# A change to a kernel

A Trainium2 kernel in Tile for eight cores. Each change is traced through the code before it is run; then its result is given, and at the end why.

## The reference

~~~python
import numpy as np
import jax
import jax.numpy as jnp
def _softmax(x, axis=-1):
    return jax.nn.softmax(x, axis=axis)
def _gelu(x):
    return jax.nn.gelu(x, approximate=True)
def _silu(x):
    return jax.nn.silu(x)
def _sigmoid(x):
    return jax.nn.sigmoid(x)
def _layernorm(x, axis=-1, eps=1e-05):
    m = jnp.mean(x, axis=axis, keepdims=True)
    v = jnp.var(x, axis=axis, keepdims=True)
    return (x - m) / jnp.sqrt(v + eps)
def _scatter_add(tgt, idx, src, axis=0):
    return tgt.at[idx].add(src)
def _segment_sum(src, seg, n):
    return jax.ops.segment_sum(src, seg, n)
kernel_name = 'mk_adj_preln_d2_adj_r2_3fe8db'
def setup_float32(seed: int=0):
    np.random.seed(seed)
    _w = jnp.asarray
    def _rec_inputs():
        import jax
        import jax.numpy as jnp
        _gk = jax.random.key(0)
        x = -0.0005207 + 1.001 * jax.random.normal(jax.random.fold_in(_gk, 1), (4096, 128), jnp.float32)
        _w = (1.0 + jnp.arange(4096, dtype=jnp.float32)) ** (-0.5)
        _w = _w / _w.mean()
        _pij = jnp.clip(0.000976562 * _w[:, None] * _w[None, :], 0.0, 1.0)
        _a = jax.random.uniform(jax.random.fold_in(_gk, 2), (4096, 4096)) < _pij
        _a = jnp.logical_or(_a, jnp.eye(4096, dtype=bool))
        _af = _a.astype(jnp.float32)
        _af = _af * jax.random.uniform(jax.random.fold_in(_gk, 3), (4096, 4096), jnp.float32, 0.05, 1)
        adj = _af
        return (x, adj)
    x, adj = _rec_inputs()
    def _L0_gnn_setup():
        import jax, jax.numpy as jnp
        import numpy as np
        N, DIM = (8192, 128)
        def _gru_cell(x, h, W_ih, W_hh, b_ih, b_hh):
            gi = x @ W_ih.T + b_ih
            gh = h @ W_hh.T + b_hh
            i_r, i_z, i_n = jnp.split(gi, 3, axis=-1)
            h_r, h_z, h_n = jnp.split(gh, 3, axis=-1)
            r = jax.nn.sigmoid(i_r + h_r)
            z = jax.nn.sigmoid(i_z + h_z)
            n = jnp.tanh(i_n + r * h_n)
            return (1.0 - z) * n + z * h
        key = jax.random.key(0)
        ks = jax.random.split(key, 8)
        states = jax.random.normal(ks[0], (N, DIM), dtype=jnp.float32)
        adj = jax.random.uniform(ks[1], (N, N), dtype=jnp.float32)
        s = 1.0 / np.sqrt(DIM)
        W_msg = jax.random.uniform(ks[2], (DIM, DIM), minval=-s, maxval=s, dtype=jnp.float32)
        b_msg = jax.random.uniform(ks[3], (DIM,), minval=-s, maxval=s, dtype=jnp.float32)
        W_ih = jax.random.uniform(ks[4], (3 * DIM, DIM), minval=-s, maxval=s, dtype=jnp.float32)
        W_hh = jax.random.uniform(ks[5], (3 * DIM, DIM), minval=-s, maxval=s, dtype=jnp.float32)
        b_ih = jax.random.uniform(ks[6], (3 * DIM,), minval=-s, maxval=s, dtype=jnp.float32)
        b_hh = jax.random.uniform(ks[7], (3 * DIM,), minval=-s, maxval=s, dtype=jnp.float32)
        return {'states': states, 'adj': adj, 'W_msg': W_msg, 'b_msg': b_msg, 'W_ih': W_ih, 'W_hh': W_hh, 'b_ih': b_ih, 'b_hh': b_hh}
    _L0_gnn_all = _L0_gnn_setup()
    _L0_gnn_in = {k: v for k, v in _L0_gnn_all.items() if k in ('W_msg', 'b_msg', 'W_ih', 'W_hh', 'b_ih', 'b_hh')}
    del _L0_gnn_all
    def _L1_gnn_setup():
        import jax, jax.numpy as jnp
        import numpy as np
        N = 4096
        D = 128
        EPS = 1e-07
        NEG = -1000000000.0
        key = jax.random.key(0)
        kx, ka, kb = jax.random.split(key, 3)
        x = jax.random.normal(kx, (N, D), dtype=jnp.float32)
        adj = jax.random.randint(ka, (N, N), 0, 2).astype(jnp.float32)
        adj = adj.at[jnp.arange(N), jnp.arange(N)].set(1.0)
        beta = jax.random.uniform(kb, (1,), dtype=jnp.float32)
        return {'x': x, 'adj': adj, 'beta': beta}
    _L1_gnn_all = _L1_gnn_setup()
    _L1_gnn_in = {k: v for k, v in _L1_gnn_all.items() if k in ('beta',)}
    del _L1_gnn_all
    return {'x': x, 'adj': adj, 'L0_gnn_W_msg': _L0_gnn_in['W_msg'], 'L0_gnn_b_msg': _L0_gnn_in['b_msg'], 'L0_gnn_W_ih': _L0_gnn_in['W_ih'], 'L0_gnn_W_hh': _L0_gnn_in['W_hh'], 'L0_gnn_b_ih': _L0_gnn_in['b_ih'], 'L0_gnn_b_hh': _L0_gnn_in['b_hh'], 'L1_gnn_beta': _L1_gnn_in['beta']}
def reference_float32(x, adj, L0_gnn_W_msg, L0_gnn_b_msg, L0_gnn_W_ih, L0_gnn_W_hh, L0_gnn_b_ih, L0_gnn_b_hh, L1_gnn_beta):
    import jax
    import jax.numpy as jnp
    def _L0_gnn_ref(states, adj, W_msg, b_msg, W_ih, W_hh, b_ih, b_hh):
        import jax, jax.numpy as jnp
        import numpy as np
        N, DIM = (8192, 128)
        def _gru_cell(x, h, W_ih, W_hh, b_ih, b_hh):
            gi = x @ W_ih.T + b_ih
            gh = h @ W_hh.T + b_hh
            i_r, i_z, i_n = jnp.split(gi, 3, axis=-1)
            h_r, h_z, h_n = jnp.split(gh, 3, axis=-1)
            r = jax.nn.sigmoid(i_r + h_r)
            z = jax.nn.sigmoid(i_z + h_z)
            n = jnp.tanh(i_n + r * h_n)
            return (1.0 - z) * n + z * h
        agg = adj @ states
        msg = jax.nn.relu(agg @ W_msg.T + b_msg)
        return _gru_cell(msg, states, W_ih, W_hh, b_ih, b_hh)
    def _L1_gnn_ref(x, adj, beta):
        import jax, jax.numpy as jnp
        import numpy as np
        N = 4096
        D = 128
        EPS = 1e-07
        NEG = -1000000000.0
        norm2 = jnp.linalg.norm(x, axis=1, keepdims=True)
        cos = beta * (x @ x.T) / (norm2 @ norm2.T + EPS)
        masked = cos + (1.0 - adj) * NEG
        P = jax.nn.softmax(masked, axis=1)
        return P @ x
    h = jnp.maximum(_layernorm(x, axis=-1), 0.0)
    x = x + _L0_gnn_ref(h, adj, L0_gnn_W_msg, L0_gnn_b_msg, L0_gnn_W_ih, L0_gnn_W_hh, L0_gnn_b_ih, L0_gnn_b_hh)
    h = jnp.maximum(_layernorm(x, axis=-1), 0.0)
    x = x + _L1_gnn_ref(h, adj, L1_gnn_beta)
    return x
_drawn_inputs = setup_float32
def setup_float32(seed=0):
    import zlib
    import numpy as np
    out = dict(_drawn_inputs(seed))
    spreads = {}
    factors = {'L0_gnn_b_msg': 6.7, 'L0_gnn_b_ih': 2.681, 'L0_gnn_b_hh': 4.664}
    for name, (base, spread) in spreads.items():
        noise = np.random.default_rng([zlib.crc32(name.encode()), seed]).standard_normal(out[name].shape)
        drawn = base * np.exp(spread * noise) if base else spread * noise
        out[name] = jnp.asarray(drawn.astype(out[name].dtype))
    for name, factor in factors.items():
        out[name] = (out[name] * factor).astype(out[name].dtype)
    return out
def setup_inputs():
    return {k: jnp.asarray(v).astype(jnp.bfloat16) for k, v in setup_float32(0).items()}
def reference(**inputs):
    out = reference_float32(**{k: v.astype(jnp.float32) for k, v in inputs.items()})
    return jax.tree.map(lambda v: v.astype(jnp.bfloat16), out)
~~~

## The kernel

This version passes the check below.

~~~python
import re
import concourse.tile as tile
from concourse import mybir
BF = mybir.dt.bfloat16
F32 = mybir.dt.float32
ACTF = mybir.ActivationFunctionType
OP = mybir.AluOpType
ENG = mybir.EngineType
GROUPS = [list(range(8))]
CORES = ("core_a", "core_b", "hbm")
NEG = 1e9
N, D, T, R = 4096, 128, 4, 8
PW = 258
SAFE = 40.0
D_UNITS = [(0, 0), (0, 1), (1, 0), (1, 1), (1, 2), (3, 3)]
F_UNITS = [(0, 2), (0, 3), (1, 3), (2, 0), (2, 2), (2, 3), (3, 0), (3, 2)]
E_UNITS = [(t, q) for t in range(T) for q in range(T) if (t, q) not in D_UNITS + F_UNITS]
EF_UNITS = E_UNITS + F_UNITS
ORDER = """
    amax01 tr01@0 tr00@1 tr03@2 amax00 amax02 amax03 h_tr@3 amx0 tr02@4 ev03:ACT dg0:ACT ev02:ACT ev00:DVE xh
    ev01:DVE agg00@5 drow00 agg01 agg02 agg03 tr10@6 w_tr@2 tr11@1 aggc0:ACT h_cp w_cp amax11 ev10:DVE amb0@4 amax10
    agg10@0 msg0 tr13@3 ev11:ACT drow01 ambc0:DVE w_half amax13 relu0:ACT amax12 amx1 tr12@6 ev13:ACT gpre0 gate0
    dsub02:POOL tr20@2 rz0 ev12:ACT agg11 tr21@4 amax21 t1a0 w10:ACT v1a0 t1b0 nn0 ev20:ACT agg12 drow12 agg13
    wn0:POOL aggc1:ACT gpre1 v1b0:DVE amax22 msg1 amax23 dg1:DVE amax31 xn0:POOL ev21:ACT bst0 relu1:ACT tr22@1
    dsub03:POOL ev22:ACT tr23@5 bag0 gate1 amax20 agg20@3 amb1@6 pin00 uu0 sq0:ACT pwa0 agg21 rz1 ev23:ACT amax33
    pin10 agg22 tr32@2 w11:POOL amx2 pwb0 t1a1 agg23 drow11 v1a1 tr30@4 t1b1 n20:ACT nn1 v1b1:DVE tr31@0 ev32:DVE
    ambc1:ACT wn1:DVE amax30 xn1:POOL ntr0@1 aggc2:ACT msg2 gpre2 dg2:ACT bst1 ev30:ACT ncp0:DVE h20:POOL relu2:DVE
    snd0 bag1 tr33@5 gate2 pin01 ev31:ACT uu1 agg30@6 rz2 qcp0:DVE pwa1 ev33:ACT agg31 sq1:DVE pin11 w12:ACT t1a2
    v1a2 t1b2 pwb1 agg32 nn2 n21:ACT amb2@2 amax32 agg33 h21:DVE ntr1@1 wn2:DVE gpre3 amx3 v1b2:POOL xn2:DVE
    aggc3:ACT drow10 dg3:ACT ncp1:DVE bst2 snd1 ambc2:ACT bag2 msg3 pin02 oo0@4 relu3:ACT qcp1:ACT S001@3 uu2 pwa2
    sq2:DVE gate3 rz3 pin12 S000@0 amb3@5 t1a3 X001 oo1@1 S101@2 v1a3 w13:ACT pwb2 t1b3 ambc3:ACT S100@6 nn3 n22:DVE
    X000 ntr2@3 wn3:DVE O001 v1b3:POOL xn3:DVE h22:POOL S010@5 bst3 S110@0 ncp2:ACT qcp2:ACT snd2 bag3 pin03 uu3 X100
    S011@3 sq3:DVE pin13 X010 X101 S210@6 pwb3 dsub32:DVE X011 S111@5 O010 X110 O000 n23:DVE ntr3@2 dsub21:DVE pwa3
    S211@3 ncp3:ACT X210 S020@0 S121@2 S120@6 h23:POOL snd3 dsub13:DVE O011 qcp3:ACT X111 S311@5 drow33 X120
    dsub23:POOL O100 G020 dsub31:DVE X121 S021@6 dsub30:DVE X020 X311 O101 S031@2 G021 S331@0 X021 G031 S130@5 O110
    X211 S131@6 dsub22:POOL O120 X031 G130 S030@3 G131 X130 O020 X131 O111 S321@2 X331 G030 O121 O130 S300@5 dexp21
    O021 G321 G300 X030 S301@6 dsub20:POOL X300 G301 S310@0 O031 O131 S320@3 rc1 O030 S330@5 X301 fo1 S221@1 X310
    S200@6 so1 G320 X320 M210:POOL S230@0 rc0 fo0 X321 X330 G221 G200 O331 M211:POOL S220@4 O300 oo2@3 S201@2 G230
    so0 G220 dexp31 X221 X220 O330 O320 O301 wr1 X230 O321 O210 O211 G201 S231@5 X200 M310:DVE O220 G231 O221 O310
    M311:POOL O311 X201 X231 O230 O200 rc3 fo3 so3 O201 O231 rc2 fo2 so2 wr3
"""
def input_shard_spec():
    return {"x": (CORES, None), "adj": (CORES, None)}
class Plan:
    def __init__(self):
        self.items = {}
    def add(self, name, eng, dur, deps, fn=None, **kw):
        engs = eng if isinstance(eng, dict) else {eng: dur}
        self.items[name] = (next(iter(engs)), fn)
    def pool(self, name, bufs):
        pass
    def run(self):
        entries = [re.fullmatch(r"(\w+?)(?::([A-Z]+))?(?:@(\d))?", entry).groups() for entry in ORDER.split()]
        assert sorted(name for name, _, _ in entries) == sorted(n for n, (_, fn) in self.items.items() if fn)
        for name, eng, bank in entries:
            first, fn = self.items[name]
            self.bank = int(bank or 0)
            fn(eng or first)
def kernel(tc, ins, outs):
    nc = tc.nc
    out = outs[0]
    with (
        tc.sbuf_pool(name="const", bufs=1) as cp,
        tc.sbuf_pool(name="work", bufs=3) as wp,
        tc.sbuf_pool(name="prob", bufs=8) as pp,
        tc.psum_pool(name="pso", bufs=1) as po,
    ):
        hall = cp.tile([128, R, T * D], BF, name="hall")
        pieces = [cp.tile([128, R, PW], BF, name=f"piece{q}") for q in range(T)]
        oalls = [cp.tile([128, R, 2, D], BF, name=f"oall{q}") for q in range(T // 2)]
        banks = [po.tile([128, 512], F32, name=f"bank{k}") for k in range(7)]
        late = cp.tile([128, R, T * D], BF, name="late")
        with (
            tc.collective(replica_groups=GROUPS,
                          shared_outs=[hall[:]] + [p[:] for p in pieces] + [o[:] for o in oalls] + [late[:]],
                          sems=11) as cc,
        ):
          with tc.manual_schedule(engines={ENG.PE, ENG.DVE, ENG.Activation, ENG.Pool, ENG.SP}):
            def send_all(k, dst, src):
                inc = cc.remote_dma_broadcast_einops(dst, src, remote_sem=cc.sems[k], repeat="R p f -> S p R f")
                cc.wait_inc(cc.sems[k], inc, acquire=[dst])
            xt = cp.tile([128, T, D], BF, name="xt")
            nc.sync.dma_start(out=xt[:], in_=ins["x"].rearrange("(p t) d -> p t d", t=T))
            A = cp.tile([128, T, N], BF, name="A")
            adj_v = ins["adj"].rearrange("(p t) j -> t p j", t=T)
            def load_a(t, c):
                return nc.sync.dma_start(out=A[:, t, c * 2048:(c + 1) * 2048],
                                         in_=adj_v[t][:, c * 2048:(c + 1) * 2048])
            load_a(0, 0)
            load_a(0, 1)
            ones = cp.tile([128, 128], BF, name="ones")
            nc.vector.memset(ones[:], 1.0)
            wst = cp.tile([128, 7, 128], BF, name="wst")
            epst = cp.tile([128, 1], F32, name="epst")
            nc.vector.memset(epst[:], 1e-5)
            warm = cp.tile([128, 2], F32, name="warm")
            nc.scalar.activation(warm[:, 0:1], epst[:], ACTF.Sqrt)
            ident = cp.tile([128, 128], BF, name="ident")
            nc.gpsimd.memset(ident[:], 0.0)
            nc.gpsimd.affine_select(out=ident[:], in_=ident[:], compare_op=OP.not_equal, fill=1.0,
                                    base=0, pattern=[[-1, 128]], channel_multiplier=1)
            brow = cp.tile([128, 512], BF, name="brow")
            nc.vector.memset(brow[:], 0.0)
            bmc = cp.tile([128, 1], BF, name="bmc")
            beta = cp.tile([128, 1], BF, name="beta")
            nc.gpsimd.dma_start(out=brow[0:1, 0:384], in_=ins["L0_gnn_b_ih"][:].unsqueeze(0))
            nc.gpsimd.dma_start(out=brow[0:1, 384:512], in_=ins["L0_gnn_b_hh"][256:384].unsqueeze(0))
            nc.gpsimd.dma_start(out=brow[1:2, 0:256], in_=ins["L0_gnn_b_hh"][0:256].unsqueeze(0))
            nc.gpsimd.dma_start(out=bmc[:], in_=ins["L0_gnn_b_msg"][:].unsqueeze(1))
            nc.gpsimd.dma_start(out=beta[:], in_=ins["L1_gnn_beta"][:].unsqueeze(0).to_broadcast([128, 1]))
            mhalf = cp.tile([128, 4], F32, name="mhalf")
            nc.vector.memset(mhalf[:], -0.5)
            send = [cp.tile([128, PW], BF, name=f"send{t}") for t in range(T)]
            for _ in range(9):
                nc.tensor.matmul(banks[5][:], ones[:], ones[:].unsqueeze(1).to_broadcast([128, 4, 128]),
                                 start=True, stop=True)
            st = cp.tile([128, T, 6], F32, name="st")
            mv = cp.tile([128, T, 2], F32, name="mv")
            for t in range(T):
                nc.vector.bn_stats(st[:, t, :], xt[:, t, :])
            for t in range(T):
                nc.vector.bn_aggr(mv[:, t, :], st[:, t, :])
            sd = cp.tile([128, T], F32, name="sd")
            rstd = cp.tile([128, T], F32, name="rstd")
            nc.scalar.activation(sd[:], mv[:, :, 1], ACTF.Sqrt, bias=epst[:])
            xc = cp.tile([128, T, D], BF, name="xc")
            for t in (0, 1, 2):
                nc.vector.tensor_scalar(xc[:, t, :], xt[:, t, :], mv[:, t, 0:1], 0.0, op0=OP.subtract, op1=OP.max)
            nc.vector.reciprocal(rstd[:], sd[:])
            nc.vector.tensor_scalar(xc[:, 3, :], xt[:, 3, :], mv[:, 3, 0:1], 0.0, op0=OP.subtract, op1=OP.max)
            h = cp.tile([128, T, D], BF, name="h")
            nc.scalar.mul(h[:, 0, :], xc[:, 0, :], rstd[:, 0:1])
            nc.vector.tensor_scalar_mul(h[:, 1, :], xc[:, 1, :], rstd[:, 1:2])
            send_all(0, hall[:, :, 0:2 * D], h[:, 0:2, :].rearrange("p t d -> p (t d)"))
            nc.scalar.mul(h[:, 3, :], xc[:, 3, :], rstd[:, 3:4])
            last_h = nc.vector.tensor_scalar_mul(h[:, 2, :], xc[:, 2, :], rstd[:, 2:3])
            nc.scalar.activation(warm[:, 1:2], epst[:], ACTF.Tanh)
            send_all(10, hall[:, :, 2 * D:], h[:, 2:4, :].rearrange("p t d -> p (t d)"))
            for t in range(1, T):
                for c in range(2):
                    if (t, c) == (1, 1):
                        nc.sync.dma_start(out=wst[:, 0, :], in_=ins["L0_gnn_W_msg"][:, :])
                        nc.sync.dma_start(out=wst[:, 1:4, :], in_=ins["L0_gnn_W_ih"].rearrange("(p g) d -> p g d", g=3))
                        nc.sync.dma_start(out=wst[:, 4:7, :], in_=ins["L0_gnn_W_hh"].rearrange("(p g) d -> p g d", g=3))
                    ld = load_a(t, c)
                    tc.add_manual_dep(ld.ins, last_h.ins.name,
                                      mybir.DependencyInfo(mybir.DependencyClass.Sync, mybir.DependencyReason.DATA),
                                      reason="send first")
            for t in range(T):
                nc.gpsimd.memset(send[t][:, 128:130], 1.0)
            xh = cp.tile([128, T, D], F32, name="xh")
            wT = cp.tile([128, 7 * 128], BF, name="wT")
            bmf = cp.tile([128, 1], F32, name="bmf")
            bsc = cp.tile([128, 1], F32, name="bsc")
            sqb = cp.tile([128, 1], F32, name="sqb")
            flag = cp.tile([128, 1], mybir.dt.int32, name="flag")
            hT = cp.tile([128, T, 128], BF, name="hT")
            AT = cp.tile([128, T, T, R, 128], BF, name="AT")
            Av = A[:].rearrange("i t (r p q) -> i t r q p", r=R, q=T)
            x1 = cp.tile([128, T, D], F32, name="x1")
            qT = cp.tile([128, T, 128], BF, name="qT")
            am4 = cp.tile([128, T, 4], F32, name="am4")
            nam = cp.tile([128, T], F32, name="nam")
            Dr = cp.tile([128, len(D_UNITS), R, 128], BF, name="Dr")
            ET = cp.tile([128, len(EF_UNITS), R, 128], BF, name="ET")
            amB = cp.tile([128, T, 128], BF, name="amB")
            ob = cp.tile([128, T, D], BF, name="ob")
            rec = cp.tile([128, T], F32, name="rec")
            Ob = po.tile([128, 512], F32, name="Ob")
            O = [None, None, None, Ob[:, 0:129]]
            V = {}
            P = Plan()
            P.pool("tp", 4)
            P.pool("ch", 2)
            P.pool("P", 8)
            P.pool("EC", 3)
            P.pool("dT", 3)
            mm = lambda *a, **k: nc.tensor.matmul(*a, skip_group_check=True, **k)
            v, s, g_, pe = "DVE", "ACT", "POOL", "PE"
            def bank32():
                return banks[P.bank][:].rearrange("p (k i) -> p k i", k=4)
            def bank16():
                return banks[P.bank][:].bitcast(BF).rearrange("p (k i) -> p k i", k=8)
            def on(eng):
                return {v: nc.vector, g_: nc.gpsimd}[eng]
            def copy(eng, dst, src):
                if eng == v:
                    nc.vector.tensor_copy(dst, src)
                else:
                    nc.scalar.copy(dst, src)
            def w_tr(e):
                V["pw"] = bank16()
                for k in range(7):
                    nc.tensor.transpose(V["pw"][:, k, :], wst[:, k, :], ident[:])
            def w_cp(e):
                pw = V["pw"]
                copy(e, wT[:, 0:128], pw[:, 0, :])
                copy(e, wT[:, 128:512].rearrange("d (p g) -> d g p", g=3), pw[:, 1:4, :])
                copy(e, wT[:, 512:896].rearrange("d (p g) -> d g p", g=3), pw[:, 4:7, :])
            def w_half(e):
                nc.vector.tensor_scalar_mul(wT[:, 768:896], wT[:, 768:896], 0.5)
                nc.vector.tensor_scalar_mul(brow[0:1, 384:512], brow[0:1, 384:512], 0.5)
                nc.vector.tensor_scalar_mul(bsc[:], beta[:], 1.0 / NEG)
                nc.vector.tensor_mul(sqb[:], beta[:], beta[:])
                nc.vector.tensor_scalar(flag[:], sqb[:], SAFE * SAFE, None, op0=OP.is_gt)
                nc.vector.tensor_copy(bmf[:], bmc[:])
            def h_tr(e):
                V["ph"] = bank16()
                for t in range(T):
                    nc.tensor.transpose(V["ph"][:, t, :], h[:, t, :], ident[:])
            P.add("w_tr", pe, 0.46, [], w_tr, take="tp", release=11.1)
            P.add("w_cp", s, 0.9, ["w_tr"], w_cp, free=["w_tr"])
            P.add("w_half", v, 0.6, ["w_cp"], w_half, release=8.5)
            P.add("xh", v, 0.62, [], lambda e: nc.vector.scalar_tensor_tensor(
                xh[:], h[:], 0.5, xt[:], op0=OP.mult, op1=OP.add), release=5.2)
            P.add("h_tr", pe, 0.27, [], h_tr, take="tp", release=5.2)
            P.add("h_cp", v, 0.35, ["h_tr"], lambda e: copy(e, hT[:], V["ph"][:, 0:T, :]), free=["h_tr"])
            P.add("hall", "N0", 0.1, [], release=8.6)
            arrive = {(0, 0): 4.3, (0, 1): 5.6, (1, 0): 10.55, (1, 1): 12.9, (2, 0): 14.5, (2, 1): 16.1,
                      (3, 0): 17.7, (3, 1): 19.25}
            for (t, c), when in arrive.items():
                P.add(f"A{t}{c}", f"N{t}{c}", 0.1, [], release=when)
            def layer0(t):
                def tr(g):
                    def f(e):
                        ps = V["ps", t, g] = bank16()
                        for k in range(8):
                            nc.tensor.transpose(ps[:, k, :], Av[:, t, g * 2 + k % 2, k // 2, :], ident[:])
                    return f
                def ev(g):
                    return lambda e: copy(e, AT[:, t, :, g * 2:g * 2 + 2, :],
                                          V["ps", t, g][:].rearrange("p (q r) i -> p q r i", q=T))
                def agg(g):
                    def f(e):
                        if g == 0:
                            V["ch", t] = banks[P.bank]
                        for k in range(8):
                            q, r = k // 2, g * 2 + k % 2
                            nc.tensor.matmul(V["ch", t][:, 0:128], hall[:, r, q * D:(q + 1) * D], AT[:, t, q, r, :],
                                             start=(g == 0 and k == 0), stop=(g == 3 and k == 7))
                    return f
                for g in range(4):
                    P.add(f"tr{t}{g}", pe, 0.53, [f"A{t}{g // 2}"], tr(g), take="tp")
                    P.add(f"ev{t}{g}", {v: 0.6, s: 0.9}, 0, [f"tr{t}{g}"], ev(g), free=[f"tr{t}{g}"])
                for g in range(4):
                    P.add(f"agg{t}{g}", pe, 0.53, [f"ev{t}{g}", "hall"] + ([f"agg{t}{g - 1}"] if g else []), agg(g),
                          take="tp" if g == 0 else None)
                def w(name, width=128, dt=F32):
                    if (name, t) not in V:
                        V[name, t] = wp.tile([128, width], dt, name=name, bufs=4)
                    return V[name, t]
                def step(name, eng, dur, deps, fn, **kw):
                    P.add(f"{name}{t}", eng, dur, [f"{d}{t}" if f"{d}{t}" in P.items else d for d in deps],
                          fn, **kw)
                def aggc(e):
                    copy(e, w("aggT", 128, BF)[:], V["ch", t][:, 0:128])
                def msg(e):
                    mm(V["ch", t][:, 0:128], wT[:, 0:128], w("aggT")[:], start=True, stop=True)
                def gpre(e):
                    mm(Ob[:], ones[:], brow[:], start=True, stop=False)
                    mm(Ob[:, 0:256], hT[:, t, :], wT[:, 512:768], start=False, stop=False)
                    mm(Ob[:, 384:512], hT[:, t, :], wT[:, 768:896], start=False, stop=True)
                def relu(e):
                    if e == s:
                        nc.scalar.activation(w("msgT", 128, BF)[:], V["ch", t][:, 0:128], ACTF.Relu, bias=bmf[:])
                    else:
                        nc.vector.tensor_scalar(w("msgT", 128, BF)[:], V["ch", t][:, 0:128], bmf[:], 0.0,
                                                op0=OP.add, op1=OP.max)
                def gate(e):
                    mm(Ob[:, 0:384], w("msgT")[:], wT[:, 128:512], start=False, stop=True)
                def rz(e):
                    nc.scalar.activation(w("rz", 256)[:], Ob[:, 0:256], ACTF.Tanh, scale=0.5)
                def t1a(e):
                    nc.vector.scalar_tensor_tensor(w("t1")[:], w("rz")[:, 0:128], 1.0, Ob[:, 384:512],
                                                   op0=OP.add, op1=OP.mult)
                def t1b(e):
                    nc.vector.tensor_add(w("t1")[:], w("t1")[:], Ob[:, 256:384])
                def nn(e):
                    nc.scalar.activation(w("nn")[:], w("t1")[:], ACTF.Tanh)
                def w1(e):
                    if e == s:
                        nc.scalar.activation(w("w1")[:], w("rz")[:, 128:256], ACTF.Copy, bias=0.5, scale=-0.5)
                    else:
                        on(e).tensor_scalar(w("w1")[:], w("rz")[:, 128:256], -0.5, 0.5, op0=OP.mult, op1=OP.add)
                def v1a(e):
                    nc.vector.scalar_tensor_tensor(w("v1")[:], w("rz")[:, 128:256], 0.5, h[:, t, :],
                                                   op0=OP.mult, op1=OP.mult)
                def v1b(e):
                    on(e).tensor_add(w("v1")[:], w("v1")[:], xh[:, t, :])
                def wn(e):
                    on(e).tensor_mul(w("w1")[:], w("w1")[:], w("nn")[:])
                def xn(e):
                    on(e).tensor_add(x1[:, t, :], w("w1")[:], w("v1")[:])
                def bst(e):
                    nc.vector.bn_stats(w("st2", 6)[:], x1[:, t, :])
                def bag(e):
                    nc.vector.bn_aggr(w("mv2", 2)[:], w("st2")[:])
                def uu(e):
                    nc.vector.tensor_scalar(w("u")[:], x1[:, t, :], w("mv2")[:, 0:1], 0.0, op0=OP.subtract, op1=OP.max)
                def pin0(e):
                    nc.vector.tensor_scalar_add(w("pin", 2)[:, 0:1], w("mv2")[:, 1:2], 1e-5)
                def pwa(e):
                    nc.gpsimd.tensor_tensor(w("pout", 1)[:], w("pin")[:, 0:1], mhalf[:, 0:1], op=OP.pow)
                def sq(e):
                    if e == v:
                        nc.vector.scalar_tensor_tensor(w("usq")[:], w("u")[:], 1.0, w("u")[:], op0=OP.mult, op1=OP.mult,
                                                       accum_out=w("su", 1)[:])
                    else:
                        nc.scalar.activation(w("usq")[:], w("u")[:], ACTF.Square, accum_out=w("su", 1)[:])
                def pin1(e):
                    nc.vector.scalar_tensor_tensor(w("pin")[:, 1:2], w("pin")[:, 0:1], 1e-7, w("su")[:],
                                                   op0=OP.mult, op1=OP.add)
                def pwb(e):
                    nc.gpsimd.tensor_tensor(w("poun", 1)[:], w("pin")[:, 1:2], mhalf[:, 0:1], op=OP.pow)
                def n2(e):
                    if e == s:
                        nc.scalar.mul(w("n2", 128, BF)[:], w("u")[:], w("poun")[:])
                    else:
                        nc.vector.tensor_scalar_mul(w("n2", 128, BF)[:], w("u")[:], w("poun")[:])
                def h2(e):
                    if e == v:
                        nc.vector.tensor_scalar_mul(send[t][:, 0:128], w("u")[:], w("pout")[:])
                    elif e == g_:
                        nc.gpsimd.tensor_scalar(send[t][:, 0:128], w("u")[:], w("pout")[:], 0.0, op0=OP.mult, op1=OP.add)
                    else:
                        nc.scalar.mul(send[t][:, 0:128], w("u")[:], w("pout")[:])
                def ntr(e):
                    V["pn", t] = bank16()
                    nc.tensor.transpose(V["pn", t][:, 0, :], w("n2")[:], ident[:])
                def ncp(e):
                    copy(e, send[t][:, 130:258], V["pn", t][:, 0, :])
                def qcp(e):
                    if e == s:
                        nc.scalar.mul(qT[:, t, :], send[t][:, 130:258], bsc[:])
                    else:
                        nc.vector.tensor_scalar_mul(qT[:, t, :], send[t][:, 130:258], bsc[:])
                def snd(e):
                    send_all(1 + t, pieces[t][:], send[t][:])
                C = 2.0
                step("aggc", {s: 0.16, v: 0.2}, 0, [f"agg{t}3"], aggc, bias=C)
                step("msg", pe, 0.07, ["aggc", "w_cp"], msg, bias=C)
                step("gpre", pe, 0.48, ["h_cp", "w_half", f"agg{t}3"] + ([f"t1b{t - 1}"] if t else []), gpre, bias=C)
                step("relu", {v: 0.26, s: 0.25}, 0, ["msg", "w_half"], relu, bias=C, free=[f"agg{t}0"])
                step("gate", pe, 0.2, ["relu", "gpre"], gate, bias=C)
                step("rz", s, 0.26, ["gate"], rz, bias=C)
                step("t1a", v, 0.2, ["rz"], t1a, bias=C)
                step("t1b", v, 0.2, ["t1a"], t1b, bias=C)
                step("nn", s, 0.2, ["t1b"], nn, bias=C)
                step("w1", {v: 0.135, g_: 0.26, s: 0.2}, 0, ["rz"], w1, bias=C)
                step("v1a", v, 0.2, ["rz"], v1a, bias=C)
                step("v1b", {v: 0.2, g_: 0.41}, 0, ["v1a", "xh"], v1b, bias=C)
                step("wn", {v: 0.2, g_: 0.41}, 0, ["w1", "nn"], wn, bias=C)
                step("xn", {v: 0.2, g_: 0.41}, 0, ["wn", "v1b"], xn, bias=C)
                step("bst", v, 0.2, ["xn"], bst, bias=C)
                step("bag", v, 0.08, ["bst"], bag, bias=C)
                step("uu", v, 0.2, ["bag"], uu, bias=C)
                step("pin0", v, 0.07, ["bag"], pin0, bias=C)
                step("pwa", g_, 0.5, ["pin0"], pwa, bias=C)
                step("sq", {v: 0.22, s: 0.3}, 0, ["uu"], sq, bias=C)
                step("pin1", v, 0.07, ["pin0", "sq"], pin1, bias=C)
                step("pwb", g_, 0.5, ["pin1"], pwb, bias=C)
                step("n2", {v: 0.2, s: 0.29}, 0, ["pwb"], n2, bias=C)
                step("h2", {v: 0.2, s: 0.29, g_: 0.34}, 0, ["pwa", "uu"], h2, bias=C)
                step("ntr", pe, 0.07, ["n2"], ntr, take="tp", bias=C)
                step("ncp", {s: 0.16, v: 0.2}, 0, ["ntr"], ncp, free=[f"ntr{t}"], bias=C)
                step("qcp", {v: 0.16, s: 0.29}, 0, ["ncp"], qcp, bias=C)
                step("snd", g_, 0.3, ["h2", "ncp"], snd, bias=C)
                step("xfer", "Q", 1.47, ["snd"], None, release=18.3)
                step("got", f"N{t}", 0.35, ["xfer"], None)
                def amax(c):
                    def f(e):
                        junk = wp.tile([128, 1024], BF, name="junk", bufs=1)
                        nc.vector.tensor_scalar(junk[:], A[:, t, c * 1024:(c + 1) * 1024], -1.0, None,
                                                op0=OP.mult, op1=OP.min, accum_out=am4[:, t, c:c + 1])
                    return f
                def amx(e):
                    nc.vector.tensor_reduce(nam[:, t:t + 1], am4[:, t, :], op=OP.min, axis=mybir.AxisListType.X)
                def dg(e):
                    if e == s:
                        nc.scalar.mul(w("dg", 128, BF)[:], ident[:], nam[:, t:t + 1])
                    else:
                        nc.vector.tensor_scalar_mul(w("dg", 128, BF)[:], ident[:], nam[:, t:t + 1])
                def amb(e):
                    V["pb", t] = banks[P.bank]
                    nc.tensor.matmul(V["pb", t][:, 0:128], ones[:], w("dg")[:], start=True, stop=True)
                def ambc(e):
                    copy(e, amB[:, t, :], V["pb", t][:, 0:128])
                for c in range(4):
                    P.add(f"amax{t}{c}", v, 0.6, [f"A{t}{c // 2}"], amax(c))
                step("amx", v, 0.1, [f"amax{t}{c}" for c in range(4)], amx)
                step("dg", {v: 0.16, s: 0.29}, 0, ["amx"], dg)
                step("amb", pe, 0.07, ["dg"], amb, take="tp")
                step("ambc", {s: 0.16, v: 0.2}, 0, ["amb"], ambc, free=[f"amb{t}"])
            for t in range(T):
                layer0(t)
            cnt = [0] * T
            def unit(t, q):
                is_d, is_f = (t, q) in D_UNITS, (t, q) in F_UNITS
                def drow(e):
                    nc.gpsimd.tensor_scalar(Dr[:, D_UNITS.index((t, q)), :, :], Av[:, t, :, q, :], 1.0, nam[:, t:t + 1],
                                            op0=OP.mult, op1=OP.add)
                def dsub(e):
                    if is_f:
                        dst = ET[:, EF_UNITS.index((t, q)), :, :]
                    else:
                        V["dT", t, q] = wp.tile([128, R, 128], BF, name="dT", bufs=4)
                        dst = V["dT", t, q][:]
                    on(e).tensor_add(dst, AT[:, t, q, :, :],
                                         amB[:, t, :].unsqueeze(1).to_broadcast([128, R, 128]))
                def dexp(e):
                    nc.scalar.activation(ET[:, EF_UNITS.index((t, q)), :, :], V["dT", t, q][:], ACTF.Exp, scale=NEG)
                def smm(half):
                    def f(e):
                        S = V["S", t, q, half] = bank32()
                        for k in range(4):
                            r = half * 4 + k
                            nc.tensor.matmul(S[:, k, :], pieces[q][:, r, 130:258], qT[:, t, :],
                                             start=True, stop=not is_d)
                            if is_d:
                                nc.tensor.matmul(S[:, k, :], Dr[:, D_UNITS.index((t, q)), r, :], ident[:],
                                                 start=False, stop=True)
                    return f
                def ex(half):
                    def f(e):
                        S = V["S", t, q, half]
                        if is_f:
                            V["P", t, q, half] = pp.tile([128, 4, 128], BF, name="P")
                            nc.scalar.activation(V["P", t, q, half][:], S[:], ACTF.Exp, scale=NEG)
                        elif is_d:
                            V["P", t, q, half] = pp.tile([128, 4, 128], BF, name="P")
                            nc.scalar.activation(V["P", t, q, half][:], S[:], ACTF.Exp, scale=NEG)
                        else:
                            V["EC", t, q, half] = wp.tile([128, 4, 128], BF, name="EC", bufs=6)
                            nc.scalar.activation(V["EC", t, q, half][:], S[:], ACTF.Exp, scale=NEG)
                    return f
                def fadd(half):
                    def f(e):
                        nc.vector.tensor_add(V["S", t, q, half][:], V["S", t, q, half][:],
                                             ET[:, EF_UNITS.index((t, q)), half * 4:half * 4 + 4, :])
                    return f
                def pm(half):
                    def f(e):
                        V["P", t, q, half] = pp.tile([128, 4, 128], BF, name="P")
                        on(e).tensor_mul(V["P", t, q, half][:], V["EC", t, q, half][:],
                                             ET[:, EF_UNITS.index((t, q)), half * 4:half * 4 + 4, :])
                    return f
                def omm(half):
                    def f(e):
                        for k in range(4):
                            mm(O[t], V["P", t, q, half][:, k, :], pieces[q][:, half * 4 + k, 0:129],
                               start=(cnt[t] == 0), stop=(cnt[t] == 31))
                            cnt[t] += 1
                    return f
                u = f"{t}{q}"
                B = (T - t) * 0.6 + (T - q) * 0.1
                if is_d:
                    P.add(f"drow{u}", g_, 1.1, [f"amx{t}"], drow)
                elif is_f:
                    P.add(f"dsub{u}", {v: 0.6, g_: 2.07}, 0, [f"ambc{t}"] + [f"ev{t}{g}" for g in range(4)], dsub)
                else:
                    P.add(f"dsub{u}", {v: 0.6, g_: 2.07}, 0, [f"ambc{t}"] + [f"ev{t}{g}" for g in range(4)], dsub, take="dT")
                    P.add(f"dexp{u}", s, 0.95, [f"dsub{u}"], dexp, free=[f"dsub{u}"])
                for half in range(2):
                    x = f"{u}{half}"
                    P.add(f"S{x}", pe, 0.53 if is_d else 0.265, [f"qcp{t}", f"got{q}"] + ([f"drow{u}"] if is_d else []),
                          smm(half), take="tp", bias=B)
                    if is_f:
                        P.add(f"G{x}", v, 0.62, [f"S{x}", f"dsub{u}"], fadd(half), free=[f"S{x}"])
                        P.add(f"X{x}", s, 0.5, [f"G{x}"], ex(half), take="P")
                        P.add(f"O{x}", pe, 0.27, [f"X{x}", "t1b3" if t == 3 else f"oo{t}"], omm(half), free=[f"X{x}"])
                    elif is_d:
                        P.add(f"X{x}", s, 0.48, [f"S{x}"], ex(half), take="P", free=[f"S{x}"], bias=B)
                        P.add(f"O{x}", pe, 0.27, [f"X{x}", "t1b3" if t == 3 else f"oo{t}"], omm(half),
                              free=[f"X{x}"], bias=B)
                    else:
                        P.add(f"X{x}", s, 0.48, [f"S{x}"], ex(half), take="EC", free=[f"S{x}"], bias=B)
                        P.add(f"M{x}", {v: 0.34, g_: 1.11}, 0, [f"X{x}", f"dexp{u}"], pm(half), take="P", free=[f"X{x}"], bias=B)
                        P.add(f"O{x}", pe, 0.27, [f"M{x}", "t1b3" if t == 3 else f"oo{t}"], omm(half),
                              free=[f"M{x}"], bias=B)
            for t in range(T):
                for q in range(T):
                    unit(t, q)
            def fin(t):
                def oo(e):
                    O[t] = banks[P.bank][:, 0:129]
                def rc(e):
                    nc.vector.reciprocal(rec[:, t:t + 1], O[t][:, 128:129])
                def fo(e):
                    nc.vector.scalar_tensor_tensor(ob[:, t, :], O[t][:, 0:128], rec[:, t:t + 1], x1[:, t, :],
                                                   op0=OP.mult, op1=OP.add)
                def so(e):
                    send_all(5 + t, oalls[t // 2][:, :, t % 2, :], ob[:, t, :])
                def wr(e):
                    k = t // 2
                    nc.sync.dma_start(out=out.rearrange("(r p k t) d -> k p r t d", r=R, p=128, k=2)[k], in_=oalls[k][:])
                if t < 3:
                    P.add(f"oo{t}", f"V{t}", 0.0, [f"qcp{t}"], oo, take="tp")
                P.add(f"rc{t}", v, 0.08, [f"O{t}{q}{k}" for q in range(T) for k in range(2)], rc)
                P.add(f"fo{t}", v, 0.26, [f"rc{t}"], fo, free=[f"oo{t}"] if t < 3 else [])
                P.add(f"so{t}", g_, 0.3, [f"fo{t}"], so)
                P.add(f"xo{t}", "Q", 0.73, [f"so{t}"], None)
                if t % 2:
                    P.add(f"wr{t}", "SP", 0.9, [f"xo{t}", f"xo{t - 1}"], wr)
                    P.add(f"wq{t}", "Q", 1.46, [f"wr{t}"], None)
                    P.add(f"wz{t}", f"NZ{t}", 1.0, [f"wq{t}"], None)
            for t in range(T):
                fin(t)
            P.run()
          big = nc.values_load(flag[0:1, 0:1], min_val=0, max_val=1)
          with tc.If(big != 0):
            raw = AT[:].rearrange("p t q r i -> p (t q r i)")
            M = raw[:, 0:8192].bitcast(F32).rearrange("p (q r i) -> p q r i", q=T, r=R)
            Pr = raw[:, 8192:12288].rearrange("p (q r i) -> p q r i", q=T, r=R)
            PT = raw[:, 12288:16384].rearrange("p (q r i) -> p q r i", q=T, r=R)
            acc = banks[6][:, 0:129]
            mx = cp.tile([128, 1], F32, name="mx")
            for t in range(T):
                for q in range(T):
                    for half in range(2):
                        S = banks[2 * half + q % 2][:].rearrange("p (k i) -> p k i", k=4)
                        for k in range(4):
                            nc.tensor.matmul(S[:, k, :], qT[:, t, :], pieces[q][:, half * 4 + k, 130:258],
                                             start=True, stop=True)
                        nc.vector.scalar_tensor_tensor(M[:, q, half * 4:half * 4 + 4, :],
                                                       Av[:, t, half * 4:half * 4 + 4, q, :], nam[:, t:t + 1], S[:],
                                                       op0=OP.add, op1=OP.add)
                nc.vector.tensor_reduce(mx[:], raw[:, 0:8192].bitcast(F32), op=OP.max, axis=mybir.AxisListType.X)
                nc.vector.tensor_scalar_mul(mx[:], mx[:], -NEG)
                nc.scalar.activation(Pr, M, ACTF.Exp, bias=mx[:], scale=NEG)
                for q in range(T):
                    ps = banks[4 + q % 2][:].bitcast(BF).rearrange("p (k i) -> p k i", k=8)
                    for r in range(R):
                        nc.tensor.transpose(ps[:, r, :], Pr[:, q, r, :], ident[:])
                    nc.vector.tensor_copy(PT[:, q, :, :], ps[:])
                    for r in range(R):
                        mm(acc, PT[:, q, r, :], pieces[q][:, r, 0:129], start=(q + r == 0), stop=(q + r == T + R - 2))
                nc.vector.reciprocal(rec[:, t:t + 1], acc[:, 128:129])
                nc.vector.scalar_tensor_tensor(ob[:, t, :], acc[:, 0:128], rec[:, t:t + 1], x1[:, t, :],
                                               op0=OP.mult, op1=OP.add)
            send_all(9, late[:], ob[:].rearrange("p t d -> p (t d)"))
            nc.sync.dma_start(out=out.rearrange("(r p t) d -> p r (t d)", r=R, p=128), in_=late[:])
~~~

## The check

Each version is built for the chip and then run in the instruction-level simulator with its race detector on. The run must end, and the outputs must be finite and agree with the reference within bounds. A version can fail by a data race, a semaphore race, a deadlock, NaN or inf, wrong values, a read of memory that it has not written, or a refusal by the build. The simulator fills memory that was never written with NaN and refuses most reads of bytes that still belong to an earlier tile. Tile gives a tile its slot at its first write; tiles of one tag take their slots in the order in which the code first writes them, while other ready work may be reordered; a deadlock over slots is found when the kernel is built.

## Change 1, to the kernel above

~~~diff
--- before.py
+++ after.py
@@ -69,10 +69,11 @@
         pieces = [cp.tile([128, R, PW], BF, name=f"piece{q}") for q in range(T)]
         oalls = [cp.tile([128, R, 2, D], BF, name=f"oall{q}") for q in range(T // 2)]
         banks = [po.tile([128, 512], F32, name=f"bank{k}") for k in range(7)]
+        fold = cp.tile([64, R, 2, D], BF, name="fold")
         late = cp.tile([128, R, T * D], BF, name="late")
         with (
             tc.collective(replica_groups=GROUPS,
-                          shared_outs=[hall[:]] + [p[:] for p in pieces] + [o[:] for o in oalls] + [late[:]],
+                          shared_outs=[hall[:]] + [p[:] for p in pieces] + [o[:] for o in oalls] + [late[:], fold[:]],
                           sems=11) as cc,
         ):
           with tc.manual_schedule(engines={ENG.PE, ENG.DVE, ENG.Activation, ENG.Pool, ENG.SP}):
@@ -489,10 +490,20 @@
                     nc.vector.scalar_tensor_tensor(ob[:, t, :], O[t][:, 0:128], rec[:, t:t + 1], x1[:, t, :],
                                                    op0=OP.mult, op1=OP.add)
                 def so(e):
-                    send_all(5 + t, oalls[t // 2][:, :, t % 2, :], ob[:, t, :])
+                    if t == 3:
+                        ov = ob[:, 3, :].rearrange("(a w) d -> w a d", w=2)
+                        for w_ in range(2):
+                            inc = cc.remote_dma_broadcast_einops(fold[:, :, w_, :], ov[w_], remote_sem=cc.sems[8], repeat="R p f -> S p R f")
+                        cc.wait_inc(cc.sems[8], 2 * inc, acquire=[fold[:]])
+                    else:
+                        send_all(5 + t, oalls[t // 2][:, :, t % 2, :], ob[:, t, :])
                 def wr(e):
                     k = t // 2
-                    nc.sync.dma_start(out=out.rearrange("(r p k t) d -> k p r t d", r=R, p=128, k=2)[k], in_=oalls[k][:])
+                    if k == 0:
+                        nc.sync.dma_start(out=out.rearrange("(r p k t) d -> k p r t d", r=R, p=128, k=2)[k], in_=oalls[k][:])
+                    else:
+                        nc.sync.dma_start(out=out.rearrange("(r a e) d -> a r e d", r=R, a=64)[:, :, 6:8], in_=fold[:])
+                        nc.sync.dma_start(out=out.rearrange("(r p t) d -> t p r d", r=R, p=128)[2], in_=oalls[1][:, :, 0, :])
                 if t < 3:
                     P.add(f"oo{t}", f"V{t}", 0.0, [f"qcp{t}"], oo, take="tp")
                 P.add(f"rc{t}", v, 0.08, [f"O{t}{q}{k}" for q in range(T) for k in range(2)], rc)
~~~

### Trace

**Step 1. The hunks.**
- Tile hunk: adds `fold = cp.tile([64, R, 2, D], BF, name="fold")`, 8·2·128·2 = 4096 bytes per partition. It is listed last in `shared_outs`; `sems=11` stays.
- `so` hunk: for t = 3, two broadcasts into `fold[:, :, w_, :]` from partition-strided views of `ob[:, 3, :]`, both on `cc.sems[8]`, then one wait for `2 * inc`. For t = 0, 1, 2 the old call stays.
- `wr` hunk: k = 0 unchanged. For k = 1 there are two DMAs to `out`: one from `fold`, one from `oalls[1][:, :, 0, :]`. PSUM and pool tags are untouched.

**Step 2. Does `fold` still fit?** Bytes per partition, small tiles taken at 32.
- Shared: hall 8192, pieces 4·4128 = 16512, oalls 8192, fold 4096, late 8192; sum 45184.
- Other constants: xt 1024, A 32768, ones 256, wst 1792, ident 256, brow 1024, send 4·544 = 2176, st 96, am4 64, xc and h 2048, xh 2048, wT 1792, hT 1024, AT 32768, x1 2048, qT 1024, Dr 6·2048 = 12288, ET 10·2048 = 20480, amB and ob 2048. The running total is 162208. Fifteen small tiles add 480, giving 162688.
- Work pool: four 256-byte names, one of 1024, six of 512 and six small ones, times 4 bufs, is 21248. junk 2048, dT 8192, EC 6144. prob 8192. Together 45824.

The total is 208512. The Trainium skill's SBUF page gives about 208 KiB usable, so about 4,300 bytes remain. Any reservation by the collective itself is not printed, but on these lines the tile fits.

**Step 3. Is the strided source legal?** `ov = ob[:, 3, :].rearrange("(a w) d -> w a d", w=2)` splits p = 2a + w. Indexing `ov[w_]` drops w, leaving dim 0 with 64 entries stepping two partitions from start w, then 128 contiguous elements. The exact-one-row rule on dim 0 is stated for compute engines. For DMAs the stated hazard is a later dim that steps partitions, and here dim 0 alone moves the partition. The destination `fold[:, :, w_, :]` is 64 × 8 × 128 against a 64 × 128 source from each of the eight cores, so the shapes agree. No printed line shows the helper refusing such a source.

**Step 4. Can the wait on `sems[8]` pass early?** Other sends use indices 0, 10, 1 to 4, 5, 6, 7 and 9, so 8 belongs to t = 3 alone. First trip w_ = 0: one broadcast from each core, worth `inc` at every receiver. Last trip w_ = 1: same shape, another `inc`. The only wait is `cc.wait_inc(cc.sems[8], 2 * inc, acquire=[fold[:]])`, the full sum of both. Two DMAs sharing one semaphore spoil an intermediate threshold, but no intermediate value is waited on here. It closes on `2 * inc`.

**Step 5. Who writes the bytes that `wr3` reads?** ORDER ends `rc3 fo3 so3 O201 O231 rc2 fo2 so2 wr3`. `so3` fills both w slots of `fold` for all eight r and acquires the whole tile. `so2` fills and acquires `oalls[1][:, :, 0, :]`. Slot `oalls[1][:, :, 1, :]` now has no writer, and the new `wr` no longer reads it. So the SBUF sources are all written first.

**Step 6. What does `fold` contain, by output row?** A core's row index is 4p + t. With p = 2a + w and t = 3 the row is r·512 + 8a + 4w + 3. So `fold[a, r, 0]` is row 8a + 3 and `fold[a, r, 1]` is row 8a + 7, within block r. Numbers for r = 0: a = 0 gives rows 3 and 7; a = 31 gives 251 and 255; a = 63 gives 507 and 511.

**Step 7. Where does the first new DMA put them?** `out.rearrange("(r a e) d -> a r e d", r=R, a=64)[:, :, 6:8]` has e = 512/64 = 8, so it names rows 8a + 6 and 8a + 7. At a = 0, row 6 receives the value for row 3 and row 7 receives its own. At a = 63, row 510 receives the value for row 507 and row 511 receives its own. The shapes are equal at 64 × 8 × 2 × 128, so a shape check sees nothing wrong. Only the w = 1 slot lands properly.

**Step 8. Does anything else write rows 8a + 3?** The k = 0 write covers t = 0 and 1, that is rows 4p and 4p + 1. The second k = 1 DMA takes index `[2]` of `"(r p t) d -> t p r d"`, rows 4p + 2: at r = 0 that is 2, 6, 10, up to 510. The first covers 8a + 6 and 8a + 7. Modulo 8, the written rows are 0, 1, 2, 4, 5, 6, 7. Residue 3 is missing: 64 rows in each of 8 blocks, 512 rows of the output.

The conditional path could write all rows through `late`, but it needs `flag`, computed as beta squared above 1600. `L1_gnn_beta` is drawn uniform in [0, 1) and has no scaling factor, so the branch is not taken. Rows 3, 11, 19 and so on are never written.

**Step 9. Do the two `wr3` DMAs race on rows 8a + 6?** Both write them, the first with row 8a + 3's value, the second with the right one. The Trainium skill's DMA page says one queue does not order two DMAs' completion, so a completion wait is needed. Tile tracks write-after-write and inserts semaphores; nothing printed takes these accesses out of that tracking. With that wait the second write wins and row 8a + 6 ends correct. Without it, this would be a DRAM race. It stays a lesser possibility.

**Step 10. Forecast.** Space, semaphore counts and source order close. The certain fault on every schedule is the `6:8` slice: residue 3 modulo 8 of the output has no writer. Memory never written holds NaN, so the finiteness test on the output should fail. Finite wrong values would need the output to start initialised, and a race would need the overlapping DRAM writes to go unordered; both rank below.

Verdict before the run: it produces NaN or inf (chance of passing: 3 in 100).

### Result

The version gave wrong values.

~~~text
AssertionError: relative error 3.532393e-01 > 2e-2
assert 0.35323931988847224 < 0.02
~~~

## Trying a fix

Steps 7 and 8 found it: slice `6:8` leaves rows 8a + 3 unwritten. The message's 0.35323931988847224 against the 0.02 bound lies close to sqrt(1/8) = 0.35355, likely those rows read as zero. The two `fold` slots need rows 8a + 3 and 8a + 7.

~~~diff
--- before.py
+++ after.py
@@ -503,5 +503,6 @@
                         nc.sync.dma_start(out=out.rearrange("(r p k t) d -> k p r t d", r=R, p=128, k=2)[k], in_=oalls[k][:])
                     else:
-                        nc.sync.dma_start(out=out.rearrange("(r a e) d -> a r e d", r=R, a=64)[:, :, 6:8], in_=fold[:])
+                        for w_ in range(2):
+                            nc.sync.dma_start(out=out.rearrange("(r a e) d -> e a r d", r=R, a=64)[4 * w_ + 3], in_=fold[:, :, w_, :])
                         nc.sync.dma_start(out=out.rearrange("(r p t) d -> t p r d", r=R, p=128)[2], in_=oalls[1][:, :, 0, :])
                 if t < 3:
~~~

Index `4 * w_ + 3` names residues 3 and 7, matching the two slots, so all eight residues are written exactly once and the overlap on rows 8a + 6 goes. Each side is 64 × 8 × 128 with contiguous rows. Space and semaphore totals stay; one DMA is added. An error this near sqrt(1/8) suggests that no second fault was hidden. The remaining risk is the schedule around the added DMA. Chance of passing: 94 in 100.

The patched version passed the check.

The pass confirms that residue 3 now gets its rows and the overlap on rows 8a + 6 is gone; it does not show what `out` held before, and the patched version was not run on a chip. The patch cures the fault and adds no order. It gives up the 512-byte output run that `6:8` formed: each of the two `fold` writes now stores 256-byte rows. No other printed line has this slip.

## Why change 1 failed

The rule is one of index arithmetic, from the code and not from a skill page: each slot of a source must be stored to the output row whose value it holds. With p = 2a + w and t = 3, a slot's row is 8a + 4w + 3, so its two rows lie four apart. The original write of `oalls[k][:]` kept t = 2 and t = 3 together, in rows 4p + 2 and 4p + 3.

A chip would be harmed too (not run): the code never stores rows 8a + 3.

The trace in hindsight. Steps 6 to 8 hold, with their rows and the 512 recount, as does the sum of 208512 in step 2. Step 10 goes wrong: "Memory never written holds NaN, so the finiteness test on the output should fail." It carried the stated NaN fill over to the `out` tensor, whose starting content no printed line fixes. The run reached a finite comparison instead. The step named the alternative, "Finite wrong values would need the output to start initialised", and ranked it lower. Without that content, only the wrong index and the missing rows were certain, and they support finite wrong values at least as well as NaN.

Step 9's overlap on rows 8a + 6 was not reported as a race. The size of the error fits the second write landing last, since a wrong value left there would have made the error clearly larger.

To carry over. When a change regroups the rows that a store writes, compute the output row of every slot and check that the destination slice names exactly those rows, each once. Where rows stay unwritten, do not assume that an output buffer starts as NaN.
